# A change to a kernel

A Trainium2 kernel in raw Bass. Each change is traced through the code before it is run; then its result is given, and at the end why.

## The inputs

From the reference program:

~~~python
kernel_name = 'mk_adaln_attn_ffn_d1_seqx_r8_7fe160'
~~~

The reference program's inputs, by name, type and shape:

~~~text
x: float32 [128, 32, 512]
itok_B_0_15: int32 [128]
itok_B_8_3872: int32 [128]
L0_cond_weights: float32 [16, 32, 32]
L0_attn_Wq_c: float32 [192, 512]
L0_attn_bq_c: float32 [192]
L0_attn_Wq_up: float32 [6144, 192]
L0_attn_bq_up: float32 [6144]
L0_attn_Wkv_c: float32 [128, 512]
L0_attn_bkv_c: float32 [128]
L0_attn_Wkv_up: float32 [8192, 64]
L0_attn_bkv_up: float32 [8192]
L0_attn_Wo: float32 [512, 128]
L0_attn_bo: float32 [512]
L0_cond2_log_dt: float32 [32]
L0_cond2_C: float32 [32, 64, 2]
L0_cond2_log_A_real: float32 [32, 64]
L0_cond2_A_imag: float32 [32, 64]
L0_cond2_D: float32 [32]
L0_ffn_qweight: int32 [512, 384]
L0_ffn_weight_scale: float32 [512, 1]
L0_ffn_weight_zero_point: float32 [512, 1]
L0_ffn_bias: float32 [512]
~~~

## The kernel

This version passes the check below. Parts that the changes do not touch are left out, as marked.

~~~python
from contextlib import ExitStack
import math
import concourse.bass as bass
from concourse import mybir
F32 = mybir.dt.float32
F32R = mybir.dt.float32r
I32 = mybir.dt.int32
ALU = mybir.AluOpType
ACT = mybir.ActivationFunctionType
AX = mybir.AxisListType
P = 128
B, C, T = 128, 32, 512
NH = 32
QL, KVL, NOPE, ROPE, VH = 192, 64, 128, 64, 128
# ... lines 15 to 17 left out
TT = T // P
# ... lines 19 to 27 left out
GH = NH // 2
GP = GH // 2
NU = 2 * NS
NG = C // 4
# ... lines 32 to 36 left out
PI_HI = 6.28125
PI_MID = math.floor((2 * math.pi - PI_HI) * 2.0 ** 20) / 2.0 ** 20
PI_LO = 2 * math.pi - PI_HI - PI_MID
PI_IN = 3.1415925
LA, LC = 16, 32
# ... lines 42 to 52 left out
def f(ap):
    return ap.bitcast(F32)
def exp_begun(dve, chain, x, k, poly):
    chain(dve.tensor_scalar(x, x, -87.0, 88.3, ALU.max, ALU.min))
    chain(dve.tensor_scalar(k, x, LOG2E, MAGIC, ALU.mult, ALU.add))
    chain(dve.tensor_scalar(k, k, MAGIC, None, ALU.subtract))
    chain(dve.scalar_tensor_tensor(out=x, in0=k, scalar=-LN2_HI, in1=x, op0=ALU.mult, op1=ALU.add))
    chain(dve.scalar_tensor_tensor(out=x, in0=k, scalar=-LN2_LO, in1=x, op0=ALU.mult, op1=ALU.add))
    chain(dve.tensor_scalar(poly, x, 1.0 / math.factorial(8), None, ALU.mult))
    for c in range(7, 3, -1):
        chain(dve.scalar_tensor_tensor(out=poly, in0=poly, scalar=1.0 / math.factorial(c), in1=x,
                                       op0=ALU.add, op1=ALU.mult))
def exp_ended(dve, chain, x, k, e2, poly):
    for c in range(3, 0, -1):
        chain(dve.scalar_tensor_tensor(out=poly, in0=poly, scalar=1.0 / math.factorial(c), in1=x,
                                       op0=ALU.add, op1=ALU.mult))
# ... lines 69 to 71 left out
    chain(dve.scalar_tensor_tensor(out=k, in0=poly, scalar=1.0, in1=two_k, op0=ALU.add, op1=ALU.mult))
    chain(dve.tensor_tensor(poly, poly, two_k, ALU.mult))
    chain(dve.scalar_tensor_tensor(out=poly, in0=two_k, scalar=-1.0, in1=poly, op0=ALU.add, op1=ALU.add))
def reduce_angle(dve, chain, theta, k):
    chain(dve.tensor_scalar(k, theta, INV_2PI, MAGIC, ALU.mult, ALU.add))
    chain(dve.tensor_scalar(k, k, MAGIC, None, ALU.subtract))
    for part in (PI_HI, PI_MID, PI_LO):
        chain(dve.scalar_tensor_tensor(out=theta, in0=k, scalar=-part, in1=theta, op0=ALU.mult, op1=ALU.add))
    chain(dve.tensor_scalar(k, theta, INV_2PI, MAGIC, ALU.mult, ALU.add))
    chain(dve.tensor_scalar(k, k, MAGIC, -2 * math.pi, ALU.subtract, ALU.mult))
    chain(dve.tensor_tensor(theta, theta, k, ALU.add))
    chain(dve.tensor_scalar(theta, theta, -PI_IN, PI_IN, ALU.max, ALU.min))
class Map:
# ... lines 85 to 89 left out
    def tile(self, name, shape, dt=F32, at=None):
        n = 4 * math.prod(shape[1:])
        if at is None:
            at = self.room(-(-n // 32) * 32)
        return self.nc.alloc_sbuf_tensor_at(name, shape, dt, offset=at)
def build(nc, d, out):
    mem = Memory(nc)
    scratch_taps = [nc.dram_tensor(f"taps_scratch{n}", (C, KROW), F32, kind="Internal").ap() for n in range(3)]
    ps = mem.ctx.enter_context(nc.psum_tensor("ps", [P, 8, 512], F32))
# ... lines 99 to 104 left out
    bq_c, bkv_c, bv_sum, l_pos = columns[:, 0:2], columns[:, 2:3], columns[:, 3:4], columns[:, 4:5]
# ... lines 106 to 116 left out
    KB = 1024
# ... lines 118 to 131 left out
    mix = [t(f"mix{n}", [P, 2, P], at=at) for n, at in enumerate((mix_at, wcT_at + 5 * KB))]
    x_low = [t(f"x_low{n}", [P, 2, ST], F32R, at=at) for n, at in enumerate((x_at, h_at + 4 * KB))]
    x_raw = [t(f"x_raw{n}", [P, 2, ST], at=at) for n, at in enumerate((x_at, h_at + 4 * KB))]
    x_high = t("x_high", [P, TT, ST], F32R, at=qt_at + 16 * KB)
    feat = t("feat", [P, 4, 64 + FEAT], at=qt_at + 24 * KB)
    q_high, q_low = ([t(f"q_{part}{n}", [P, ST], F32R, at=(q_at + (2 * k + n) * 2 * KB if n < 2 else h_at + 2 * k * KB))
                      for n in (0, 2, 1)] for k, part in enumerate(("high", "low")))
# ... lines 139 to 146 left out
    o_sum = t("o_sum", [VH, C, B], at=o_at)
# ... lines 148 to 152 left out
    w_raw = [t(f"w_raw{g}", [P, 4 * QL + 4 * KVL], at=at) for g, at in enumerate(
# ... lines 154 to 159 left out
    block_row = t("block_row", [P, 1], at=zh_at + 384)
    row_in_block = t("row_in_block", [P, 1], at=zh_at + 416)
# ... lines 162 to 178 left out
    xk, xp, xr, inv, ang, kk, sin1, sin2, t1, t2, w_re, w_im, q_re, q_im = (
        small(n, [C, NMODE]) for n in "xk xp xr inv ang kk sin1 sin2 t1 t2 w_re w_im q_re q_im".split())
    par = small("par", [C, 4, 2 * NMODE])
    theta = o_sum[:, :, 64:128]
# ... lines 183 to 186 left out
    turns = o_sum[:, :, 48:64].rearrange("p (h x) c -> p h x c", x=4)
    R, RX, RW = 6, 4, 6
    sc_last = t("sc_last", [P, 4, 4 * (GH // 4), C], at=wcT_at)
    pT_last = [t(f"pT_last{n}", [P, 4, GH // 4, C], at=at + 2 * KB * (n % 2)) for n, at in
               enumerate((h_at + 4 * KB, h_at + 4 * KB, ph_at, ph_at))]
# ... lines 192 to 197 left out
    z_scale = t("z_scale", [P, TT], at=wcT_at + 11 * KB + 64)
    bits_of = t("bits_of", [P, 1], I32, at=wcT_at + 11 * KB + 96)
    unit_of = t("unit_of", [P, 1], at=wcT_at + 11 * KB + 128)
    bo_c, s_c, z_c, fb_c = (cols[:, k, :] for k in range(4))
    row_kind = t("row_kind", [P, 1], I32, at=zh_at + 448)
# ... lines 203 to 208 left out
    ones_r = t("ones_r", [P, P], F32R, at=m_at + 11 * KB)
# ... lines 210 to 212 left out
    x_t = [t(f"x_t{n}", [P, TT, 4, B], at=at) for n, at in enumerate((m_at + 24 * KB, sc_at, qt_at, qt_at + 8 * KB))]
    y = [t(f"y{n}", [P, TT, B], at=m_at + (32 + 2 * n) * KB) for n in range(2)]
    rest = [t(f"rest{n}", [P, 4, B], at=m_at + (36 + 2 * n) * KB) for n in range(RW)]
    x1_high = [t(f"x1_high{n}", [P, TT, 4, B], F32R, at=at) for n, at in enumerate((qt_at + 16 * KB, zh_at))]
    x1_low = [t(f"x1_low{n}", [P, TT, 4, B], F32R, at=at) for n, at in enumerate((qt_at + 24 * KB, zh_at + 8 * KB))]
    y_high = [t(f"y_high{n}", [P, TT, 4, B], F32R, at=wvT_at + 8 * n * KB) for n in range(2)]
    y_low = [t(f"y_low{n}", [P, TT, 4, B], F32R, at=zl_at + 8 * n * KB) for n in range(2)]
    y_sum = t("y_sum", [P, 4, B], at=c_at)
    y_pair = [t(f"y_pair{n}", [P, 2, B], at=c_at + (6 + n) * KB) for n in range(2)]
    sum_high = t("sum_high", [P, 4, B], F32R, at=c_at + 2 * KB)
    sum_low = t("sum_low", [P, 4, B], F32R, at=c_at + 4 * KB)
    o_high = [t(f"o_high{n}", [VH, 4, B], F32R, at=ph_at + 2 * n * KB) for n in range(2)]
# ... lines 225 to 241 stand in the diff
    w_in = [mem.sem(f"w_in{n}") for n in range(QUADS)]
    rope_in = [mem.sem(f"rope_in{n}") for n in range(QUADS)]
    gather_in = [mem.sem(f"gather_in{n}") for n in range(2)]
    ring_x = [mem.sem(f"ring_x{n}") for n in range(RX)]
    ring_toep = [mem.sem(f"ring_toep{n}") for n in range(R)]
    stored = [mem.sem(f"stored{n}") for n in range(RW)]
    BT, BS, BZ, BO, BX = 0, 2, 4, 6, 7
    ZBANK = ((BZ, BZ + 1, BX, BO), (BT, BT + 1, BZ, BZ + 1))
    LATE_ZBANK = ((BX, BZ, BZ + 1, BO), (BZ, BZ + 1, BT, BS))
    LAST_ZBANK = ((BT, BT + 1, BS, BS + 1), (BZ, BZ + 1, BX, BT))
    FOLD_BANK = (BT, BS)
    SBANK = (BS, BS + 1, BX, BT)
    FIRST_SBANK = (BT, BX, BS, BS + 1)
    WEIGHT_BANK = (BO, BO, BZ + 1, BO, BZ + 1, BO, BZ + 1, BZ)
    MIXED_BANK = (BX, BZ + 1, BZ)
    FEAT_BANK = (BS, BS + 1, BT + 1, BT)
    TAP_BANK = (BZ, BX)
    F_BANK, TOTAL_BANK = (2, 3, 7), BO
# ... lines 260 to 267 stand in the diff
    z_bank = lambda u, m_, b: (LAST_ZBANK if u == LAST else LATE_ZBANK if u == LAST - 1 else ZBANK)[m_][b]
    z_part = lambda tile, m_, b: tile[:, 4 * m_:4 * m_ + 4, :, 32 * b:32 * b + 32].rearrange("p a n c -> p n a c")
    z_made = lambda u, m_, b: ps[:, z_bank(u, m_, b), :].rearrange("p (n a c) -> p n a c", n=4, c=C)
    fold_bank = lambda u, j: FOLD_BANK[j // 2 % 2]
    run_of = lambda ap: ap.rearrange("p a b -> p (a b)")
    flat = lambda ap: ap.rearrange("p a n -> p (a n)")
    q_flat = lambda q: sc_last[:, q].rearrange("p a c -> p (a c)")
    EARLY = B - SB
    by_h = lambda n, hs: parT[:, n, hs].unsqueeze(2).unsqueeze(3).broadcast_to([P, HC, 4, LA])
# ... lines 277 to 280 left out
    def mixed_in(part):
        return ps[:, MIXED_BANK[part], :]
    with nc.Block() as block:
        @block.sync
        def _(sp):
# ... lines 286 to 313 left out
            for k in range(1, NS):
                load_x(k)
                if k == 5:
                    sp.wait_ge(s["taps_done"], 5)
                    for n, part in enumerate((taps_high, taps_low, taps)):
                        sp.dma_start(scratch_taps[n][:, KPAD:KPAD + T].rearrange("h (a c) -> a h c", a=LA),
                                     f(part) if n < 2 else part).then_inc(s["taps_stored"], 16)
            sp.wait_ge(s["kv_ready"], NS)
            sp.dma_start(qw[:], d["ffn_words"]).then_inc(s["ffn_in"], 16)
            sp.dma_start(len_i[:], d["itok_B_8_3872"].partition_broadcast(P)).then_inc(s["len_in"], 16)
            sp.dma_start(cols[:], d["columns"]).then_inc(s["cols_in"], 16)
            sp.dma_start(z_row[:], d["zero_row"].partition_broadcast(P)).then_inc(s["row_in"], 16)
            sp.dma_start(woT_raw[:], d["woT"]).then_inc(s["wo_in"], 16)
            def load_x1(g):
                sp.dma_start(x_t[g % RX][:], d["x_channels"][g]).then_inc(ring_x[g % RX], 16)
            def load_toep(c):
                for part, tile in ((0, toep_high[c % R]), (1, toep_low[c % R])):
                    src = bass.AP(scratch_taps[part].tensor, c * KROW, [[1, P], [1, (TT - 1) * P]])
# ... lines 332 to 334 left out
            def store(i):
                sp.wait_ge(s["res_done"], i + 1)
                sp.dma_start(out[i // 4, :, i % 4], rest[i % RW][:]).then_inc(stored[i % RW], 16)
# ... lines 338 to 349 left out
            for c in range(C + 6):
# ... lines 351 to 357 left out
                if c >= 8 and c % 4 == 0 and c // 4 + 2 < NG:
                    sp.wait_ge(s["rest_ended"], c - 4)
                    load_x1(c // 4 + 2)
            for n in range(RW):
                sp.wait_ge(stored[n], 16 * len(range(n, C, RW)))
        @block.gpsimd
        def _(pool):
            col = lambda ap: ap.rearrange("(p a) -> p a", a=1)
            pool.iota(l_pos[:], pattern=[[0, 1]], base=0, channel_multiplier=1,
# ... lines 367 to 369 left out
            pool.memset(block_of[:], 0.0).then_inc(s["blocks_ready"], 1)
            pool.wait_ge(s["blocks_ready"], 1)
            for b in range(4):
                pool.memset(block_of[32 * b:32 * b + 32, b:b + 1], 1.0).then_inc(s["blocks_ready"], 1)
            pool.wait_ge(s["ident_ready"], 1)
            pool.wait_ge(s["blocks_ready"], 5)
# ... lines 376 to 378 left out
            def gather(i):
                if i >= 2:
                    pool.wait_ge(s["mix_ready"], i - 1)
# ... lines 382 to 386 left out
            def masked(k):
                if k >= 1:
                    pool.wait_ge(s["kv_ready"], k)
                for j in range(2):
                    pool.wait_ge(gather_in[j], 32 * (k + 1))
                    pool.tensor_tensor(mix[j][:].rearrange("p g (b e) -> p g b e", b=4),
                                       gathered[j][:].unsqueeze(2).broadcast_to([P, 2, 4, C]),
                                       block_of[:].unsqueeze(1).unsqueeze(3).broadcast_to([P, 2, 4, C]),
                                       ALU.mult).then_inc(s["mix_ready"], 1)
            pool.wait_ge(s["row_ready"], 1)
            gather(0)
            gather(1)
            pool.wait_ge(s["blocks_ready"], 5)
# ... lines 400 to 412 left out
            def chain(ins):
                steps[0] += 1
                ins.then_inc(s["pool_step"], 1)
                pool.wait_ge(s["pool_step"], steps[0])
            def summed(k):
# ... lines 418 to 421 left out
                pool.tensor_tensor(o_sum[:, :, SB * k:SB * k + SB].rearrange("p c b -> p b c"), o_part[0][:], o_part[1][:],
# ... lines 423 to 435 left out
            def values_low(n):
                pool.wait_ge(s["wvT_high_done"], n + 1)
                pool.tensor_tensor(wvT_low[:, 4 * n:4 * n + 4, :], wvT_raw[:, 4 * n:4 * n + 4, :],
                                  f(wvT_high[:, 4 * n:4 * n + 4, :]), ALU.subtract).then_inc(s["wvT_done"], 1)
# ... lines 440 to 457 left out
            chain(pool.tensor_tensor(t1[:], t1[:], t2[:], ALU.subtract))
# ... lines 459 to 466 left out
            chain(pool.tensor_tensor(w_re[:], t1[:], t2[:], ALU.subtract))
# ... lines 468 to 488 left out
            pool.wait_ge(s["cols_in"], 16)
            chain(pool.tensor_scalar(z_scale[:], z_c, 0.0, 63.0, ALU.max, ALU.min))
            chain(pool.tensor_scalar(z_scale[:], z_scale[:], MAGIC, None, ALU.add))
            chain(pool.tensor_scalar(z_scale[:], z_scale[:], MAGIC, None, ALU.subtract))
            chain(pool.tensor_tensor(z_scale[:], z_scale[:], z_c, ALU.subtract))
            pool.tensor_tensor(z_scale[:], z_scale[:], s_c, ALU.mult).then_inc(s["z_scaled"], 1)
            pool.wait_ge(s["row_in"], 16)
            chain(pool.tensor_scalar(z_row[:], z_row[:], 0.0, 63.0, ALU.max, ALU.min))
            chain(pool.tensor_scalar(z_row[:], z_row[:], MAGIC, None, ALU.add))
            chain(pool.tensor_scalar(z_row[:], z_row[:], MAGIC, None, ALU.subtract))
            pool.wait_ge(s["len_in"], 16)
            chain(pool.tensor_copy(len_f[:], len_i[:]))
            for k in range(TT):
                pool.tensor_scalar(mask[:, k, :], len_f[:], l_pos[:, 0:1], float(P * k), ALU.subtract,
                                   ALU.is_gt).then_inc(s["mask_ready"], 1)
                pool.wait_ge(s["mask_ready"], k + 1)
            pool.wait_ge(s["t_ready"], GH * LAST)
            for k in range(TT):
                pool.wait_ge(s["wf_ready"], k + 1)
                pool.tensor_tensor(wfT[:, k, :], q_float[:, k, :], z_row[:], ALU.subtract).then_inc(s["wfT_done"], 1)
                pool.wait_ge(s["wfT_done"], k + 1)
            front(LAST - 1)
            pool.memset(f(ones_r[:]), 1.0).then_inc(s["ones_ready"], 1)
# ... lines 512 to 518 stand in the diff
                    pool.wait_ge(s["rest_begun"], i + 1)
                    pool.tensor_tensor(rest[i % RW][:], rest[i % RW][:], x_t[g % RX][:, n], ALU.add).then_inc(s["rest_ended"], 1)
                if c < C:
                    g, ch = c // 4, c % 4
                    pool.wait_ge(s["yh_done"], c + 1)
                    if g >= 2 and ch == 0:
                        pool.wait_ge(s["f_ready"], 4 * (g - 1))
                    pool.tensor_tensor(y_low[g % 2][:, :, ch, :], y[c % 2][:], f(y_high[g % 2][:, :, ch, :]),
                                       ALU.subtract).then_inc(s["yl_done"], 1)
                    pool.wait_ge(s["y_paired"], c + 1)
                    if g >= 1 and ch == 0:
                        pool.wait_ge(s["sum_low_done"], g)
                    pool.tensor_tensor(y_sum[:, ch, :], y_pair[c % 2][:, 0, :], y_pair[c % 2][:, 1, :],
                                       ALU.add).then_inc(s["y_summed"], 1)
        @block.tensor
        def _(pe):
# ... lines 535 to 545 left out
            def project_first():
                for tt in range(TT):
# ... lines 548 to 552 left out
                    for n in range(4):
                        mm = projected(0, n, tt, True)
                        if tt == TT - 1:
                            mm.then_inc(s["feat_ready"], 1)
            def project(k):
                u = 2 * k - 1
                for n in range(4):
# ... lines 560 to 567 left out
                    for tt in range(TT):
                        if n == 0:
                            pe.wait_ge(s["xl_done"], 4 * k + tt + 1)
                        mm = projected(k, n, tt, True)
                    mm.then_inc(s["feat_ready"], 1)
            def mix_features(k):
                pe.wait_ge(s["feat_done"], 4 * k + 4)
                pe.wait_ge(s["mix_ready"], 2 * k + 2)
# ... lines 576 to 578 left out
                for part, made in enumerate(("q_ready", "qca_ready", "kv_ready")):
                    for n in range(4):
                        mm = pe.matmul(mixed_in(part)[:, P * n:P * n + P], feat[:, n, P * part:P * part + P],
                                       mix[n // 2][:, n % 2, :], start=True, stop=True)
                    mm.then_inc(s[made], 1)
            def turn_latent(k):
                pe.wait_ge(s["kv_done"], k + 1)
                if k == 0:
                    pe.wait_ge(s["mb_done"], 2 * QUADS - 2)
                else:
                    pe.wait_ge(s["zl_done"], 16 * k)
                for g in range(4):
                    mm = pe.transpose(ps[:, BZ + 1, 64 * g:64 * g + 64], kv[0:64, g * P:(g + 1) * P], ident[0:64, 0:64])
                mm.then_inc(s["ct_ready"], 1)
            def products(g):
                pe.wait_ge(w_in[g], 32 if g == 0 else 16)
                if g == 1:
                    pe.wait_ge(s["mb_done"], 2)
# ... lines 597 to 600 left out
                elif g >= 2:
                    pe.wait_ge(s["mb_done"], 2 * (g - 1))
                bank = WEIGHT_BANK[g]
                for p in range(2):
                    for c in range(3):
                        for e in range(2):
                            j, part = 2 * p + e, (c + e) % 3
                            pe.matmul(ps[64 * e:64 * e + 64, bank, 64 * (3 * p + c):64 * (3 * p + c) + 64],
                                      w_raw[g][:, QL * j + 64 * part:QL * j + 64 * part + 64],
                                      w_raw[g][:, 4 * QL + KVL * j:4 * QL + KVL * (j + 1)], start=True, stop=True)
                for p in range(2):
                    for e in range(2):
                        j = 2 * p + e
                        mm = pe.matmul(ps[64 * e:64 * e + 64, bank, 384 + p:385 + p],
                                       w_raw[g][:, 4 * QL + KVL * j:4 * QL + KVL * (j + 1)],
                                       bq_n[:, 4 * g + j:4 * g + j + 1], start=True, stop=True)
                mm.then_inc(s["fold_ready"], 1)
            def turned_par():
                pe.wait_ge(s["par_ready"], 1)
                pe.wait_ge(s["mb_done"], 2 * QUADS - 4)
                for n in range(4):
                    mm = pe.transpose(ps[:, BO, n * C:(n + 1) * C], par[:, n, :], ident[0:C, 0:C])
                mm.then_inc(s["par_turned"], 1)
            def fold(u, j0, j1):
# ... lines 625 to 631 left out
                def both(j, weights, moving, c, start=False, stop=False):
                    for e in range(2):
                        rows = slice(64 * e, 64 * e + 64)
                        mm = pe.matmul(ps[:, fold_bank(u, j) + e, :], weights[rows, (GH * g + j) // 2, c, :],
                                       moving[c][rows, :], start=start, stop=stop)
                        if stop:
                            mm.then_inc(s["t_ready"], 1)
# ... lines 639 to 665 left out
            def scores(u, n):
# ... lines 667 to 677 left out
                for b in range(4):
                    tok = slice((4 * n + b) * C, (4 * n + b + 1) * C)
                    mm = pe.matmul(ps[32 * b:32 * b + 32, s_bank(u, n), :], kv[:, tok], qt[:, :, tok], start=True, stop=True)
                mm.then_inc(s["s_ready"], 1)
            def scores_last(q):
# ... lines 683 to 687 left out
                for n in range(4):
                    for b in range(4):
                        tok = slice((4 * n + b) * C, (4 * n + b + 1) * C)
                        mm = pe.matmul(ps[32 * b:32 * b + 32, LAST_SBANK[q], P * n:P * n + P], kv[:, tok],
                                       qt[:, 4 * q:4 * q + 4, tok], start=True, stop=True)
                mm.then_inc(s["s_ready"], 1)
            def value_block(u, m_, turned, probs):
                for n in range(4):
                    pe.wait_ge(s["turn_done"], turned(n))
                    for b in range(4):
                        rows = slice(32 * b, 32 * b + 32)
                        for e in range(2):
                            mm = pe.matmul(ps[64 * e:64 * e + 64, z_bank(u, m_, b), P * n:P * n + P], ctok[rows, n, :],
                                           probs(rows, n, e), start=True, stop=True)
                mm.then_inc(s["z_ready"], 1)
            def values(u, m_):
                v = u + 1
                if m_ == 0:
# ... lines 706 to 708 left out
                    if u == 0:
                        pe.wait_ge(s["parT_done"], 1)
                        pe.wait_ge(s["mb_done"], 2 * QUADS)
# ... lines 712 to 726 left out
            def values_last(h):
# ... lines 728 to 733 left out
                for q in (2 * h, 2 * h + 1):
                    pe.wait_ge(s["turn_done"], 4 * LAST + q + 1)
                    for n in range(4):
                        for b in range(4):
                            rows = slice(32 * b, 32 * b + 32)
                            for e in range(2):
                                o = P * n + 64 * (q % 2)
                                mm = pe.matmul(ps[64 * e:64 * e + 64, z_bank(LAST, h, b), o:o + 64], ctok[rows, n, :],
                                               pT_last[q][rows, n, e:4:2, :], start=True, stop=True)
                mm.then_inc(s["z_ready"], 1)
            def output(u, n):
# ... lines 745 to 749 left out
                for a in (2 * n, 2 * n + 1):
                    p = GP * g + a
                    mm = three(ps[:, BO, :], wvT_high[:, p, :], wvT_low[:, p, :], flat(z_high[:, a]), flat(z_low[:, a]),
                               a == 0, a == GP - 1 and u < LAST - 1)
                if n == 3:
                    mm.then_inc(s["out_done"], 1)
# ... lines 756 to 765 left out
            def output_last_low(half):
                pe.wait_ge(s["zl_done"], 8 * LAST + 4 + 2 * half + 2)
                part = lambda tile, a: tile[:, a, :, 64 * half:64 * half + 64]
                for a in range(4, GP):
                    mm = three(ps[:, BO, :].rearrange("p (n c) -> p n c", n=4)[:, :, 64 * half:64 * half + 64],
                               wvT_high[:, GP + a, :], wvT_low[:, GP + a, :], part(z_high, a), part(z_low, a),
                               False, half == 1 and a == GP - 1)
                if half == 1:
                    mm.then_inc(s["out_done"], 1)
            def tap_products(n):
# ... lines 776 to 780 left out
                for h in range(16 * n, 16 * n + 16):
                    mm = pe.matmul(ps[0:LA, TAP_BANK[n], (h % 16) * LC:(h % 16 + 1) * LC], g_t[:, h, :],
                                   theta[:, h, 2 * LA:NL], start=True, stop=True)
                mm.then_inc(s["taps_ready"], 1)
# ... lines 785 to 857 left out
            output_last_high()
            for half in range(2):
                output_last_low(half)
            def attention_out(g, tt):
                i = 4 * g + tt
                if tt == 0:
                    pe.wait_ge(s["ol_done"], g + 1)
                if i == 0:
                    pe.wait_ge(s["ol_early"], 1)
# ... lines 867 to 874 stand in the diff
            def convolved(c):
                g, ch, q = c // 4, c % 4, c % 2
                if ch == 0:
                    pe.wait_ge(s["x1_low_done"], 4 * g + 4)
                pe.wait_ge(ring_toep[c % R], 48 * (c // R + 1))
                if c >= 2:
                    pe.wait_ge(s["y_done"], c - 1)
                for e in range(TT - 1):
                    rows = slice(e * P, (e + 1) * P)
                    three(ps[:, 4 + q, e * P:T].rearrange("p (t b) -> p t b", b=B), toep_high[c % R][:, rows],
                          toep_low[c % R][:, rows], x1_high[g % 2][:, 0:TT - e, ch, :], x1_low[g % 2][:, 0:TT - e, ch, :],
                          e == 0, False)
                pe.matmul(ps[:, 4 + q, (TT - 1) * P:T], toep_far[c % R][:], x_t[g % RX][:, 0, ch, :], start=False,
                          stop=True).then_inc(s["conv_ready"], 1)
            def total(g):
                pe.wait_ge(s["sum_low_done"], g + 1)
                if g == 0:
                    pe.wait_ge(s["o_last"], 2)
                    pe.wait_ge(s["ones_ready"], 1)
                else:
# ... lines 895 to 901 stand in the diff
                if i == 0:
                    pe.wait_ge(s["wfT_done"], TT)
                if i < 3:
                    pe.wait_ge(s["x1_done"], i + 3)
                else:
                    pe.wait_ge(s["res_done"], i - 2)
# ... lines 908 to 934 stand in the diff
            act.dma_start(cond_rows[:], d["cond_rows"]).then_inc(s["cond_in"], 16)
            act.wait_ge(s["const_ready"], 2)
            act.copy(warm[:], ones[:])
            def x_rounded(k, tt):
                act.wait_ge(x_loaded[tt], 16 * (k + 1))
                if k >= 1:
                    act.wait_ge(s["s_ready"], 4 * (2 * k - 1) + 4)
                act.copy(x_high[:, tt, :], half_tile(x_raw, tt)).then_inc(s["xh_done"], 1)
            def feat_taken(k, n):
# ... lines 944 to 946 left out
            def projected_ab(k):
# ... lines 948 to 950 left out
                act.activation(q_high[0][:], mixed_in(0), ACT.Identity,
                               bias=bq_c[:, 0:1]).then_inc(s["q_high_done"], 1)
            def projected_ca(k):
                act.wait_ge(s["qca_ready"], k + 1)
                act.activation(q_high[2][:], mixed_in(1), ACT.Identity,
                               bias=bq_c[:, 1:2]).then_inc(s["q_high_done"], 1)
# ... lines 957 to 960 left out
            def projected_kv(k):
                act.wait_ge(s["kv_ready"], k + 1)
                act.activation(kv[:], mixed_in(2), ACT.Identity, bias=bkv_c[:, 0:1]).then_inc(s["kv_done"], 1)
# ... lines 964 to 984 left out
            def fold(u, j0, j1):
                if u == 0 and j0 == 0:
                    act.wait_ge(s["bias_in"], 16 * 6)
                for j in range(j0, j1):
# ... lines 989 to 991 left out
                    if u < 2 and j % 4 == 0:
                        act.wait_ge(s["mb_done"], 2 * (h // 4) + 2)
                    act.wait_ge(s["t_ready"], GH * u + j + 1)
                    act.activation(qt[:, j, :], ps[:, fold_bank(u, j) + j % 2, :], ACT.Identity,
                                   bias=m_bias[:, h:h + 1]).then_inc(s["qt_done"], 1)
# ... lines 997 to 1002 left out
            def values(u, m_, b0, b1):
                act.wait_ge(s["z_ready"], 2 * u + m_ + 1)
                if u == 0 and m_ == 0 and b0 == 0:
                    act.wait_ge(s["fold_ready"], QUADS)
                    act.wait_ge(s["taps_stored"], 48)
                    act.wait_ge(s["bias_done"], 1)
                    act.wait_ge(s["row_ready"], 1)
# ... lines 1010 to 1012 left out
            def part_taken(u):
                act.wait_ge(s["out_done"], u + 1)
                if u >= 2:
                    act.wait_ge(s["o_done"], u // 2)
                tile = o_part[u % 2][:].rearrange("p b c -> p (b c)")
                if u % 2 == 0:
                    act.activation(tile, ps[:, BO, :], ACT.Identity, bias=bv_sum[:, 0:1]).then_inc(s["part_done"], 1)
                else:
                    act.copy(tile, ps[:, BO, :]).then_inc(s["part_done"], 1)
            def output(n):
                first = SB * (NS - 1) + 8 * n
                act.activation(o_sum[:, :, first:first + 8].rearrange("p c b -> p b c"),
                               ps[:, BO, n * HT:(n + 1) * HT].rearrange("p (b c) -> p b c", b=8), ACT.Identity,
# ... lines 1026 to 1032 stand in the diff
                act.copy(woT_high[:], woT_raw[:]).then_inc(s["woT_high_done"], 1)
            for tt in range(TT):
                act.wait_ge(wc_in[tt], 16)
                act.copy(wcT_high[:, tt, :], wcT_raw[:, tt, :]).then_inc(s["wcT_high_done"], 1)
                x_rounded(0, tt)
            act.dma_start(bq_n[:], d["bq_nope"]).then_inc(w_in[0], 16)
            act.dma_start(m_bias[64:P, :], d["bq_rope"]).then_inc(s["bias_in"], 16)
            act.dma_start(bv_n[:], d["bv"]).then_inc(s["bias_in"], 16)
            act.dma_start(bq_c[:, 0:1], col(d["L0_attn_bq_c"][0:P])).then_inc(s["bias_in"], 16)
            act.dma_start(bq_c[0:64, 1:2], col(d["L0_attn_bq_c"][P:QL])).then_inc(s["bias_in"], 16)
# ... lines 1043 to 1146 left out
            act.copy(o_high[0][:, :, 0:EARLY], o_sum[:, 0:4, 0:EARLY]).then_inc(s["oh_early"], 1)
            act.wait_ge(s["out_done"], NU)
            act.activation(o_high[0][:, :, EARLY:].rearrange("p c b -> p b c"),
                           ps[:, BO, :].rearrange("p (b c) -> p b c", b=SB)[:, :, 0:4], ACT.Identity,
                           bias=bv_sum[:, 0:1]).then_inc(s["oh_done"], 1)
            act.wait_ge(s["ol_done"], 1)
            output(0)
            output(1)
            def split(g):
                if g >= 2:
                    act.wait_ge(s["a_ready"], 4 * (g - 1))
                if g == 1:
                    act.wait_ge(s["o_last"], 2)
                act.copy(o_high[g % 2][:], o_sum[:, 4 * g:4 * g + 4, :]).then_inc(s["oh_done"], 1)
            def x1_rounded(i):
                g, tt = i // 4, i % 4
                act.wait_ge(s["x1_done"], i + 1)
# ... lines 1164 to 1189 stand in the diff
                    act.wait_ge(s["y_done"], c + 1)
                    if g >= 2 and ch == 0:
                        act.wait_ge(s["f_ready"], 4 * (g - 1))
                    act.copy(y_high[g % 2][:, :, ch, :], y[c % 2][:]).then_inc(s["yh_done"], 1)
        @block.vector
        def _(dve):
            rows = lambda n: flat(sc[:, n]).rearrange("p (r c) -> p r c", c=C)
            stat = lambda n: row_stat[:, n, :]
            wide = lambda n: stat(n).unsqueeze(2).broadcast_to([P, 2 * GP, C])
            steps = [0]
            def chain(ins):
                steps[0] += 1
                ins.then_inc(s["step"], 1)
                dve.wait_ge(s["step"], steps[0])
            def x_rest(k, tt):
                dve.wait_ge(s["xh_done"], 4 * k + tt + 1)
                dve.tensor_tensor(half_tile(x_low, tt), half_tile(x_raw, tt), f(x_high[:, tt, :]), ALU.subtract).then_inc(s["xl_done"], 1)
            def projected_ab(k):
                dve.wait_ge(s["q_high_done"], 2 * k + 1)
                dve.scalar_tensor_tensor(out=q_low[0][:], in0=mixed_in(0), scalar=bq_c[:, 0:1],
                                         in1=f(q_high[0][:]), op0=ALU.add,
                                         op1=ALU.subtract).then_inc(s["q_done"], 1)
            def projected_ca(k):
                dve.wait_ge(s["q_high_done"], 2 * k + 2)
                dve.scalar_tensor_tensor(out=q_low[2][:], in0=mixed_in(1), scalar=bq_c[:, 1:2],
                                         in1=f(q_high[2][:]), op0=ALU.add,
                                         op1=ALU.subtract).then_inc(s["q_done"], 1)
# ... lines 1217 to 1220 left out
            def weights_low(g):
                pair = lambda tile, k: tile[:, 2 * g:2 * g + 2, :, 64 * k:64 * k + 64].rearrange("p a c n -> p (a c) n")
                dve.wait_ge(s["rope_high"], g + 1)
                dve.tensor_tensor(pair(m_low, 1), rope_raw[:, 2 * g:2 * g + 2].rearrange("p a c n -> p (a c) n"),
                                  f(pair(m_high, 1)), ALU.subtract)
                dve.wait_ge(s["fold_high"], g + 1)
                dve.tensor_tensor(pair(m_low, 0), ps[:, WEIGHT_BANK[g], 0:384].rearrange("p (a n) -> p a n", n=64),
                                  f(pair(m_high, 0)), ALU.subtract).then_inc(s["fold_done"], 1)
                for e in range(2):
                    dve.tensor_copy(m_bias[0:64, 4 * g + e:4 * g + 4:2],
                                    ps[64 * e:64 * e + 64, WEIGHT_BANK[g], 384:386]).then_inc(s["mb_done"], 1)
# ... lines 1232 to 1234 left out
            def below_max(u, n):
# ... lines 1236 to 1238 left out
                dve.tensor_tensor(rows(n), rows(n), wide(n), ALU.subtract).then_inc(s["sub_done"], 1)
# ... lines 1240 to 1248 left out
            def values(u, m_, b0, b1):
                for b in range(b0, b1):
                    dve.wait_ge(s["zh_done"], 8 * u + 4 * m_ + b + 1)
                    dve.tensor_tensor(z_part(z_low, m_, b), z_made(u, m_, b), f(z_part(z_high, m_, b)),
                                      ALU.subtract).then_inc(s["zl_done"], 1)
# ... lines 1254 to 1258 left out
            def angle_step(c, k):
# ... lines 1260 to 1268 left out
                if k == 3:
                    chain(dve.tensor_scalar(tu, tu, MAGIC, None, ALU.subtract))
                if 4 <= k < 7:
                    part = (PI_HI, PI_MID, PI_LO)[k - 4]
                    chain(dve.scalar_tensor_tensor(out=th, in0=tu, scalar=-part, in1=th, op0=ALU.mult, op1=ALU.add))
# ... lines 1274 to 1278 left out
                if k == 9:
                    chain(dve.tensor_scalar(tu, tu, MAGIC, -2 * math.pi, ALU.subtract, ALU.mult))
# ... lines 1281 to 1285 left out
            def angles(first, last):
                for i in range(first, last):
                    angle_step(i // 12, i % 12)
            def taps_taken(n):
                dve.wait_ge(s["taps_ready"], n + 1)
                dve.tensor_copy(taps[:, 16 * n:16 * n + 16, :],
                                ps[0:LA, TAP_BANK[n], :].rearrange("a (h c) -> a h c", c=LC)).then_inc(s["taps_done"], 1)
            dve.memset(busy[:], 1.0).then_inc(s["busy_ready"], 1)
            for b in range(4):
# ... lines 1295 to 1311 stand in the diff
            ea, dt = ek[:, 0:NMODE], ek[:, NMODE:NMODE + 1]
            dta_re, dta_im = par[:, 0, 0:NMODE], par[:, 1, 0:NMODE]
            for tt in range(TT):
                dve.wait_ge(s["wcT_high_done"], tt + 1)
                dve.tensor_tensor(wcT_low[:, tt, :], wcT_raw[:, tt, :], f(wcT_high[:, tt, :]),
                                  ALU.subtract).then_inc(s["wcT_done"], 1)
                x_rest(0, tt)
            for n in range(2, 4):
                dve.wait_ge(s["feat_ready"], n + 1)
# ... lines 1321 to 1323 left out
            dve.tensor_reduce(bv_sum[:], bv_n[:], AX.X, ALU.add).then_inc(s["bias_done"], 1)
# ... lines 1325 to 1361 left out
            for u in range(1, LAST):
# ... lines 1363 to 1370 left out
                if u == LAST - 1:
                    dve.wait_ge(s["ffn_in"], 16)
                    for k in range(TT):
                        dve.tensor_tensor(qw[:, k, :], qw[:, k, :], bits_of[:].broadcast_to([P, T]),
                                          ALU.bitwise_and).then_inc(s["bits_taken"], 1)
# ... lines 1376 to 1407 left out
                if u == 8:
# ... lines 1409 to 1414 left out
                    dve.tensor_tensor(taps_low, taps, f(taps_high), ALU.subtract).then_inc(s["taps_done"], 1)
# ... lines 1416 to 1418 left out
            def begun_last(q):
                n = 4 * LAST + q + 1
                if q == 0:
                    dve.wait_ge(s["wfT_done"], TT)
# ... lines 1423 to 1427 left out
                dve.tensor_tensor(last_rows(q), last_rows(q), last_wide(q), ALU.subtract).then_inc(s["sub_done"], 1)
# ... lines 1429 to 1439 left out
            dve.tensor_tensor(woT_low[:], woT_raw[:], f(woT_high[:]), ALU.subtract).then_inc(s["woT_done"], 1)
# ... lines 1441 to 1453 left out
            dve.wait_ge(s["oh_done"], 1)
            dve.scalar_tensor_tensor(out=o_low[0][:, :, EARLY:].rearrange("p c b -> p b c"),
                                     in0=ps[:, BO, :].rearrange("p (b c) -> p b c", b=SB)[:, :, 0:4],
                                     scalar=bv_sum[:, 0:1],
                                     in1=f(o_high[0][:, :, EARLY:]).rearrange("p c b -> p b c"), op0=ALU.add,
                                     op1=ALU.subtract).then_inc(s["ol_done"], 1)
            def split(g):
                dve.wait_ge(s["oh_done"], g + 1)
                dve.tensor_tensor(o_low[g % 2][:], o_sum[:, 4 * g:4 * g + 4, :], f(o_high[g % 2][:]),
                                  ALU.subtract).then_inc(s["ol_done"], 1)
            def x1_made(i):
                g, tt = i // 4, i % 4
                dve.wait_ge(s["a_ready"], i + 1)
                if tt == 0:
                    dve.wait_ge(ring_x[g % RX], 16 * (g // RX + 1))
                if i == 0:
                    dve.wait_ge(s["cols_in"], 16)
                x1 = run_of(x_t[g % RX][:, tt])
                dve.scalar_tensor_tensor(out=x1, in0=ps[:, a_bank(i), :], scalar=bo_c[:, tt:tt + 1], in1=x1, op0=ALU.add,
                                         op1=ALU.add).then_inc(s["x1_done"], 1)
            def x1_rest(i):
                g, tt = i // 4, i % 4
                dve.wait_ge(s["x1_high_done"], i + 1)
                dve.tensor_tensor(x1_low[g % 2][:, tt], x_t[g % RX][:, tt], f(x1_high[g % 2][:, tt]),
# ... lines 1478 to 1500 stand in the diff
                    if c >= 2:
                        dve.wait_ge(s["yl_done"], c - 1)
                    dve.tensor_tensor(y[c % 2][:], ps[:, 4 + c % 2, :].rearrange("p (t b) -> p t b", t=TT), mask[:],
                                      ALU.mult).then_inc(s["y_done"], 1)
                    dve.wait_ge(s["y_done"], c + 1)
                    if c >= 2:
                        dve.wait_ge(s["y_summed"], c - 1)
                    dve.tensor_tensor(y_pair[c % 2][:], y[c % 2][:, 0:2, :], y[c % 2][:, 2:4, :],
                                      ALU.add).then_inc(s["y_paired"], 1)
                if ch == 0 and 1 <= g <= NG:
                    dve.wait_ge(s["sum_high_done"], g)
                    dve.tensor_tensor(sum_low[:], y_sum[:], f(sum_high[:]), ALU.subtract).then_inc(s["sum_low_done"], 1)
                if c + AHEAD < C:
                    x1_rest(c + AHEAD)
# ... lines 1515 to 1519 left out
def kernel(**inputs):
# ... lines 1521 to 1530 left out
    laid["x_channels"] = turned(x).reshape(B, NG, 4, TT, P).transpose(1, 4, 3, 2, 0)
# ... lines 1532 to 1553 left out
    out = nc.dram_tensor("out_0", (NG, P, TT, 4, B), F32, kind="ExternalOutput").ap()
# ... lines 1555 to 1557 left out
~~~

## The check

Each version is built for the chip and then run in the instruction-level simulator with its race detector on. The run must end, and the outputs must be finite and agree with the reference within bounds. A version can fail by a data race, a semaphore race, a deadlock, NaN or inf, wrong values, a read of memory that it has not written, or a refusal by the build. The simulator fills memory that was never written with NaN and refuses most reads of bytes that still belong to an earlier tile. The race detector takes semaphore waits and drains, with what follows from them, as order. Queue order serves between TensorE's matmuls and transposes, except in the row-tile case below; on another engine it does not order a compute instruction's write after an earlier compute instruction's read, whatever the distance. It also counts as data races, when nothing orders them, two engines on one PSUM bank and 32-partition quadrant, reads included; two matmuls from different row tiles of one tiling mode into one bank and quadrant; and two Pool instructions in which different Q7 cores both read or both write the same 16 partitions, the cores being counted from each operand's start partition. A wait on an engine's compute instruction covers its earlier compute instructions. Most reads of SBUF or PSUM bytes last written under another tensor's name are refused, padding included.

## Change 1, to the kernel above

~~~diff
--- before.py
+++ after.py
@@ -225,17 +225,17 @@
     o_low = [t(f"o_low{n}", [VH, 4, B], F32R, at=ph_at + (4 + 2 * n) * KB) for n in range(2)]
     weight_names = ("busy_ready wv_in bias_in cond_in ident_ready const_ready wcT_high_done "
                     "wcT_done rope_high fold_ready fold_high fold_done wvT_high_done wvT_done "
-                    "block_rows row_step row_ready blocks_ready mix_ready bias_done mb_done").split()
+                    "block_rows row_ready blocks_ready mix_ready bias_done mb_done").split()
     attention_names = ("xh_done xl_done feat_ready feat_done q_ready kv_ready "
                        "qca_ready q_high_done q_crossed q_done q_copied kv_done ct_ready ct_done t_ready qt_done s_ready s_taken "
                        "max_done sub_done exp_done sum_done inv_done norm_done turn_done z_ready "
                        "zh_done zl_done out_done part_done o_done o_last qt_last").split()
     taps_names = ("ssm_in step ssm_const zero_ready sin_go sin_done par_ready par_turned parT_done turn_go turn_sin "
                   "decay_go decay_done pool_step gf_ready taps_ready taps_done taps_stored").split()
-    ffn_names = ("kind_step ffn_in wo_in len_in cols_in ones_ready row_in bits_taken wf_ready wfT_done mask_ready z_scaled oh_early ol_early "
+    ffn_names = ("ffn_in wo_in len_in cols_in ones_ready row_in bits_taken wf_ready wfT_done mask_ready z_scaled oh_early ol_early "
                  "woT_high_done woT_done").split()
     channel_names = ("oh_done ol_done a_ready x1_done x1_high_done x1_low_done conv_ready y_done y_paired y_summed yh_done yl_done "
-                     "sum_high_done sum_low_done total_ready rest_begun rest_ended f_ready res_done").split()
+                     "sum_high_done sum_low_done total_ready rest_begun rest_ended last_begun last_ended f_ready res_done").split()
     s = {n: mem.sem(n) for n in weight_names + attention_names + taps_names + ffn_names + channel_names}
     wc_in = [mem.sem(f"wc_in{n}") for n in range(TT)]
     x_loaded = [mem.sem(f"x_loaded{n}") for n in range(TT)]
@@ -260,8 +260,11 @@
     LAST_SBANK = (BX, BZ, BX, BT + 1)
     LAST = NU - 1
     AHEAD = 5
-    a_bank = lambda i: (0, 1, 2, 3, 7)[i] if i < AHEAD else (i - AHEAD) % 2
+    a_bank = lambda i: (0, 1, 2, 3, 7)[i] if i < 5 else (i - 5) % 2
     BUSY = 2
+    KIND_STEPS = 6
+    FIRST_A = 7
+    BY_DVE_LAST = (C - 2, C - 1)
     s_bank = lambda u, n: (FIRST_SBANK if u == 0 else SBANK)[n]
     BY_DVE = (GH - 3, GH - 1)
     qt_count = lambda u, j: GH * u + j - 2 * max(0, min(u, LAST) - 1) - (sum(h < j for h in BY_DVE) if 1 <= u < LAST else 0)
@@ -512,7 +515,12 @@
             pool.wait_ge(s["oh_early"], 1)
             pool.tensor_tensor(o_low[0][:, :, 0:EARLY], o_sum[:, 0:4, 0:EARLY], f(o_high[0][:, :, 0:EARLY]),
                                ALU.subtract).then_inc(s["ol_early"], 1)
-            for c in range(C + 5):
+            pool.wait_ge(s["oh_done"], 2)
+            pool.tensor_tensor(o_low[1][:], o_sum[:, 4:8, :], f(o_high[1][:]), ALU.subtract).then_inc(s["ol_done"], 1)
+            for i in range(2):
+                pool.wait_ge(s["x1_high_done"], i + 1)
+                pool.tensor_tensor(x1_low[0][:, i], x_t[0][:, i], f(x1_high[0][:, i]), ALU.subtract).then_inc(s["x1_low_done"], 1)
+            for c in range(C + 3):
                 i = c - 5
                 if i >= 0:
                     g, n = i // 4, i % 4
@@ -867,8 +875,8 @@
                     pe.wait_ge(s["woT_done"], 1)
                     pe.wait_ge(s["zl_done"], 8 * NU)
                     pe.wait_ge(s["s_taken"], 4 * NU)
-                if i >= AHEAD:
-                    pe.wait_ge(s["x1_done"], i - 1 if i >= AHEAD + 2 else i - AHEAD + 1)
+                if i >= 5:
+                    pe.wait_ge(s["x1_done"], i - 1 if i >= 7 else i - 4)
                 part = slice(tt * P, (tt + 1) * P)
                 three(ps[:, a_bank(i), :], woT_high[:, part], woT_low[:, part], run_of(o_high[g % 2][:]),
                       run_of(o_low[g % 2][:])).then_inc(s["a_ready"], 1)
@@ -895,7 +903,7 @@
                     pe.wait_ge(s["rest_begun"], 4 * g)
                 pe.matmul(ps[:, TOTAL_BANK, :], ones_r[:], run_of(sum_high[:]), start=True, stop=False)
                 pe.matmul(ps[:, TOTAL_BANK, :], ones_r[:], run_of(sum_low[:]), start=False, stop=True).then_inc(s["total_ready"], 1)
-            def through_ffn(g, n):
+            def ffn_high(g, n):
                 i = 4 * g + n
                 if n == 0:
                     pe.wait_ge(s["yh_done"], 4 * g + 4)
@@ -908,27 +916,34 @@
                 for k in range(TT):
                     pe.matmul(ps[:, F_BANK[i % 3], :], wfT[:, k, n * P:(n + 1) * P], run_of(y_high[g % 2][:, k]), start=(k == 0),
                               stop=False)
+            def ffn_low(g, n):
+                i = 4 * g + n
                 if n == 0:
                     pe.wait_ge(s["yl_done"], 4 * g + 4)
                 for k in range(TT):
                     mm = pe.matmul(ps[:, F_BANK[i % 3], :], wfT[:, k, n * P:(n + 1) * P], run_of(y_low[g % 2][:, k]), start=False,
                                    stop=(k == TT - 1))
                 mm.then_inc(s["f_ready"], 1)
-            for i in range(AHEAD):
+            for i in range(FIRST_A):
                 attention_out(i // 4, i % 4)
             for c in range(C):
                 g, ch = c // 4, c % 4
-                if c + AHEAD < C:
-                    attention_out((c + AHEAD) // 4, (c + AHEAD) % 4)
-                if g >= 1 and ch == 1:
-                    total(g - 1)
                 convolved(c)
                 if g >= 1:
-                    through_ffn(g - 1, ch)
-            through_ffn(NG - 1, 0)
+                    if ch == 1:
+                        total(g - 1)
+                    ffn_high(g - 1, ch)
+                    ffn_low(g - 1, ch)
+                if c + FIRST_A < C:
+                    attention_out((c + FIRST_A) // 4, (c + FIRST_A) % 4)
+            ffn_high(NG - 1, 0)
+            ffn_high(NG - 1, 1)
+            ffn_low(NG - 1, 0)
             total(NG - 1)
-            for n in range(1, 4):
-                through_ffn(NG - 1, n)
+            ffn_low(NG - 1, 1)
+            for n in range(2, 4):
+                ffn_high(NG - 1, n)
+                ffn_low(NG - 1, n)
         @block.scalar
         def _(act):
             col = lambda ap: ap.rearrange("(p a) -> p a", a=1)
@@ -1026,7 +1041,7 @@
                                bias=bv_sum[:, 0:1]).then_inc(s["o_last"], 1)
             def ffn_float(k):
                 act.wait_ge(s["bits_taken"], k + 1)
-                act.wait_ge(s["kind_step"], 5)
+                act.wait_ge(s["step"], KIND_STEPS)
                 act.activation(q_float[:, k, :], qw[:, k, :], ACT.Identity, scale=unit_of[:, 0:1]).then_inc(s["wf_ready"], 1)
             def wo_high():
                 act.wait_ge(s["wo_in"], 16)
@@ -1164,26 +1179,32 @@
                 if g >= 2 and tt == 0:
                     act.wait_ge(s["conv_ready"], 4 * (g - 1))
                 act.copy(x1_high[g % 2][:, tt], x_t[g % RX][:, tt]).then_inc(s["x1_high_done"], 1)
-            for i in range(TT):
+            def rest_slot(i):
+                if i >= RW:
+                    act.wait_ge(stored[i % RW], 16 * (i // RW))
+            split(1)
+            for i in range(AHEAD):
                 x1_rounded(i)
-            split(1)
-            x1_rounded(TT)
-            for c in range(C + 5):
+            for c in range(C + 3):
                 g, ch, i = c // 4, c % 4, c - 5
                 if ch == 0 and 1 <= g <= NG:
                     act.wait_ge(s["y_summed"], 4 * g)
                     if g >= 2:
                         act.wait_ge(s["total_ready"], g - 1)
                     act.copy(sum_high[:], y_sum[:]).then_inc(s["sum_high_done"], 1)
-                if ch == 1 and 2 <= g + 2 < NG:
+                if ch == 0 and 2 <= g + 2 < NG:
                     split(g + 2)
                 if i >= 0:
                     act.wait_ge(s["total_ready"], i // 4 + 1)
                     act.wait_ge(s["z_scaled"], 1)
-                    if i >= RW:
-                        act.wait_ge(stored[i % RW], 16 * (i // RW))
+                    rest_slot(i)
                     act.activation(run_of(rest[i % RW][:]), ps[:, TOTAL_BANK, :], ACT.Identity, bias=fb_c[:, i % 4:i % 4 + 1],
                                    scale=z_scale[:, i % 4:i % 4 + 1]).then_inc(s["rest_begun"], 1)
+                if c == C:
+                    for j in BY_DVE_LAST:
+                        rest_slot(j)
+                        act.activation(run_of(rest[j % RW][:]), run_of(x_t[(NG - 1) % RX][:, j % 4]), ACT.Identity,
+                                       bias=fb_c[:, j % 4:j % 4 + 1]).then_inc(s["last_begun"], 1)
                 if c + AHEAD < C:
                     x1_rounded(c + AHEAD)
                 if c < C:
@@ -1295,17 +1316,12 @@
                 dve.memset(block_row[32 * b:32 * b + 32, :], 32.0 * b).then_inc(s["block_rows"], 1)
             dve.wait_ge(s["const_ready"], 1)
             dve.wait_ge(s["block_rows"], 4)
-            dve.tensor_tensor(row_in_block[:], l_pos, block_row[:], ALU.subtract).then_inc(s["row_step"], 1)
-            dve.wait_ge(s["row_step"], 1)
-            dve.tensor_copy(row_kind[:], l_pos).then_inc(s["kind_step"], 1)
-            dve.wait_ge(s["kind_step"], 1)
-            dve.tensor_scalar(row_kind[:], row_kind[:], 3, None, ALU.bitwise_and).then_inc(s["kind_step"], 1)
-            dve.wait_ge(s["kind_step"], 2)
-            dve.tensor_scalar(unit_of[:], row_kind[:], 1.0, None, ALU.is_equal).then_inc(s["kind_step"], 1)
-            dve.wait_ge(s["kind_step"], 3)
-            dve.tensor_scalar(bits_of[:], unit_of[:], 4032.0 - 63.0, 63.0, ALU.mult, ALU.add).then_inc(s["kind_step"], 1)
-            dve.wait_ge(s["kind_step"], 4)
-            dve.tensor_scalar(unit_of[:], unit_of[:], 1.0 / 64.0 - 1.0, 1.0, ALU.mult, ALU.add).then_inc(s["kind_step"], 1)
+            chain(dve.tensor_tensor(row_in_block[:], l_pos, block_row[:], ALU.subtract))
+            chain(dve.tensor_copy(row_kind[:], l_pos))
+            chain(dve.tensor_scalar(row_kind[:], row_kind[:], 3, None, ALU.bitwise_and))
+            chain(dve.tensor_scalar(unit_of[:], row_kind[:], 1.0, None, ALU.is_equal))
+            chain(dve.tensor_scalar(bits_of[:], unit_of[:], 4032.0 - 63.0, 63.0, ALU.mult, ALU.add))
+            chain(dve.tensor_scalar(unit_of[:], unit_of[:], 1.0 / 64.0 - 1.0, 1.0, ALU.mult, ALU.add))
             dve.wait_ge(s["cond_in"], 16)
             dve.tensor_scalar(row_of[:], cond_rows[:], 32.0, row_in_block[:, 0:1], ALU.mult,
                               ALU.add).then_inc(s["row_ready"], 1)
@@ -1478,23 +1494,32 @@
                                   ALU.subtract).then_inc(s["x1_low_done"], 1)
             for i in range(TT):
                 x1_made(i)
-            for i in range(TT):
+            for i in range(2, TT):
                 x1_rest(i)
-            split(1)
             x1_made(TT)
             x1_rest(TT)
             dve.wait_ge(s["mask_ready"], TT)
             for c in range(C + 6):
                 g, ch, i = c // 4, c % 4, c - 6
+                if c == C + 2:
+                    dve.wait_ge(s["total_ready"], NG)
+                    for n, j in enumerate(BY_DVE_LAST):
+                        dve.wait_ge(s["last_begun"], n + 1)
+                        dve.scalar_tensor_tensor(out=run_of(rest[j % RW][:]), in0=ps[:, TOTAL_BANK, :],
+                                                 scalar=z_scale[:, j % 4:j % 4 + 1], in1=run_of(rest[j % RW][:]), op0=ALU.mult,
+                                                 op1=ALU.add).then_inc(s["last_ended"], 1)
                 if i >= 0:
-                    dve.wait_ge(s["rest_ended"], i + 1)
+                    if i in BY_DVE_LAST:
+                        dve.wait_ge(s["last_ended"], i - BY_DVE_LAST[0] + 1)
+                    else:
+                        dve.wait_ge(s["rest_ended"], i + 1)
                     dve.wait_ge(s["f_ready"], i + 1)
                     dve.scalar_tensor_tensor(out=run_of(rest[i % RW][:]), in0=ps[:, F_BANK[i % 3], :],
                                              scalar=s_c[:, i % 4:i % 4 + 1], in1=run_of(rest[i % RW][:]), op0=ALU.mult,
                                              op1=ALU.add).then_inc(s["res_done"], 1)
                 if c + AHEAD < C:
                     x1_made(c + AHEAD)
-                if ch == 2 and 2 <= g + 2 < NG:
+                if ch == 0 and 2 <= g + 2 < NG:
                     split(g + 2)
                 if c < C:
                     dve.wait_ge(s["conv_ready"], c + 1)
~~~

### Trace

1. Hunks in order.
 - Names: `row_step` and `kind_step` go; `last_begun` and `last_ended` come.
 - Constants: `a_bank` is written with 5; `KIND_STEPS` 6, `FIRST_A` 7, `BY_DVE_LAST` (30, 31).
 - Pool: takes `o_low[1]` (`ol_done`) and `x1_low[0]` tiles 0 and 1 (`x1_low_done`); its loop ends at C + 3.
 - PE: `attention_out` waits are rewritten; `through_ffn` is split; seven `attention_out` calls run ahead; the tail is reordered.
 - Scalar: waits `step` >= 6; `split(1)` moves first; splits move to ch 0; rests 30 and 31 are prepared from `x_t` under `last_begun`.
 - Vector: row-kind ops use `chain`; `x1_rest(0)`, `x1_rest(1)` and `split(1)` leave; at c = 34 it reads `TOTAL_BANK` for j = 30, 31.

2. Does `step` >= 6 cover `unit_of`? The Vector chain numbers row_in_block 1, row_kind 2 and 3, unit_of 4, bits_of 5, unit_of 6. The printed stretch before these has no chain call. Each chain waits for its own count, so increments cannot overtake one another. Count 6 is the final `unit_of` write. `row_in_block` is finished before `row_of` uses it. This closes.

3. A banks. Items 0..6 use banks 0, 1, 2, 3, 7, 0, 1. Item 5 waits `x1_done` >= 1 (item 0 evacuated) and item 6 waits 2. Item 7, in bank 0 after item 5, waits 6, exactly item 5's evacuation. Item 31, in bank 0 after 29, waits 30. The bank-2 and bank-3 users in the FFN still pass `pe.wait_ge(s["x1_done"], i + 3)` for i < 3: F item 0 needs item 2, item 1 needs item 3, item 2 in bank 7 needs item 4. This closes.

4. `ol_done` now has two incrementing engines. Vector makes count 1. Scalar passes `act.wait_ge(s["ol_done"], 1)` before `split(1)`, so Pool's `pool.wait_ge(s["oh_done"], 2)` follows count 1. Could Vector's `split(2)` increment precede Pool's? Vector first runs `x1_made(4)`, which waits `a_ready` >= 5; PE item 4 waits `ol_done` >= 2. Only Vector's first and Pool's one can make 2. The increments are therefore totally ordered, and this one closes.

5. `x1_low_done` also has two incrementing engines.
 - Pool: `for i in range(2)`, `wait_ge(x1_high_done, i + 1)`, subtract, `.then_inc(s["x1_low_done"], 1)`: tiles 0 and 1.
 - Vector: `for i in range(2, TT): x1_rest(i)` gives tiles 2 and 3; then `x1_made(TT)`, `x1_rest(TT)` gives tile 4, of group 1.
 - PE: `convolved(0)` waits `x1_low_done` >= 4 and reads `x1_low[0][:, 0:TT - e, 0, :]`, all four tiles at e = 0.
 Can tile 4's increment arrive before Pool's tile 1? `x1_made(4)` needs `a_ready` >= 5, hence `ol_done` >= 2, which Pool posts before its x1 loop, so it says nothing of tiles 0 and 1. `x1_rest(4)` needs `x1_high_done` >= 5, posted by Scalar after `x1_done` 5; Scalar waits for no `x1_low_done`. `mask_ready` is older Pool work and is awaited afterwards. Nothing holds tile 4 behind Pool.
 So Vector's 2, 3, 4 plus Pool's 0 make 4 while `x1_low[0][:, 1]` is unwritten. Alternatively Pool's 0 and 1 plus Vector's 2 and 3 make it. Different increment sets meet one wait. Only tile 5 is held back, since it follows Vector's wait on `conv_ready` 1. This is a semaphore race, and the read of tile 1 is unordered behind it.

6. Does a later wait repeat it? At g = 1 PE waits 8, and Vector's tile 8 is issued at c = 3 after `conv_ready` 4. Items 0..7 total 8, and `x1_rest(8)` could make an eighth without Pool's tile 1 only if Pool were very late. By c = 3 Vector has passed `dve.wait_ge(s["yl_done"], c - 1)`, which Pool posts after its x1 ops. Later waits close; the g = 0 wait stays open.

7. Deadlock around the start? Scalar `x1_rounded(4)` needs `x1_done` 5, Vector needs `x1_high_done` 3 and 4 first, which Scalar gives from `x1_done` 3 and 4. PE's seven items need `x1_done` 1 and 2 only. Scalar `split(2)` needs `a_ready` 4. No cycle appears. In the tail, `ffn_high(7, 1)` is i = 29 and waits `res_done` 27; Vector reaches item 26 at c = 32 without needing total 8, so this closes too.

8. Rests 30 and 31. Slots are 0 and 1; `rest_slot` waits 80 on each, after items 24 and 25 are stored. Scalar writes them before `last_begun`, Vector waits 1 then 2, and the `last_ended` counts 1 and 2 match items 30 and 31. `x_t[(NG - 1) % RX]` is slot 3, whose items 30 and 31 have been rounded from x1 earlier. The data is sound.

9. Who else reads `TOTAL_BANK` at that time? Scalar at c = 33 and 34 reads `ps[:, TOTAL_BANK, :]` for rests 28 and 29 after `total_ready` 8. Vector at c = 34 reads the same bank after `total_ready` 8 and `last_begun` 2. `last_begun` was posted at Scalar's c = 32, before those reads. Vector's last `rest_ended` wait was 28, from item 27. Scalar's `stored[4]` and `stored[5]` waits (64) concern items 22 and 23. Nothing orders the two readers. The Trainium skill's PSUM page says two engines on one bank and quadrant collide, reads included. This is a second fault, a bank conflict, at the end of the kernel.

10. Weighing. Both faults are properties of the printed waits. The count on `x1_low_done` is ambiguous at the very first convolution, where two engines post unordered increments and one wait needs 4 of 5 possible. The `TOTAL_BANK` reads are unordered only in the last group, much later. The first to be met is expected to be the semaphore race, with the PSUM bank data race as the alternative.

Verdict before the run: it fails with a semaphore race (chance of passing: 4 in 100).

### Result

The version failed with a semaphore race.

~~~text
SemaphoreRace: DVE (I-10614) increments semaphore 191:x1_low_done from 4 to 5 and is not ordered after PE (I-6634)'s wait for it >= 4, which can be met by Pool (I-830) (incremented it to 1), Pool (I-832) (incremented it to 2) and also by Pool (I-830) (incremented it to 1) and this update: on hardware the wait may pass after either.
~~~

## Trying a fix

Step 5 found this: DVE's 4-to-5 update of `x1_low_done` is `x1_rest(TT)`, PE's wait >= 4 is `convolved(0)`, and Pool's 1 and 2 are tiles 0 and 1. Vector must hold tile 4 behind all four counts. Step 9's unordered `TOTAL_BANK` readers are mended too.

~~~diff
--- before.py
+++ after.py
@@ -1498,4 +1498,5 @@
                 x1_rest(i)
             x1_made(TT)
+            dve.wait_ge(s["x1_low_done"], TT)
             x1_rest(TT)
             dve.wait_ge(s["mask_ready"], TT)
@@ -1504,4 +1505,5 @@
                 if c == C + 2:
                     dve.wait_ge(s["total_ready"], NG)
+                    dve.wait_ge(s["rest_begun"], BY_DVE_LAST[0])
                     for n, j in enumerate(BY_DVE_LAST):
                         dve.wait_ge(s["last_begun"], n + 1)
~~~

Before tile 4 only Pool's two and Vector's two increments exist, so count 4 means all four tiles, and the fifth follows the counted ones. Pool's tiles need only `x1_high_done` 2, so no cycle arises. `rest_begun` 30 puts Scalar's reads for rests 28 and 29 before Vector's; those need stores of items 22 and 23 only. A fault resting on left-out lines remains the risk. Chance of passing: 85 in 100.

The patched version passed the check.

The pass bears out the two waits together; neither was run alone, and nothing was run on a chip. The `x1_low_done` wait is a cure, but not the sole one: Vector "must hold" is too strong, as Pool could have its own semaphore. "need only `x1_high_done` 2" omits `oh_early` and `oh_done` 2; "stores of items 22 and 23 only" omits `total_ready`.

## Why change 1 failed

The deciding rule is the message's own: a wait must not be one that different increments can meet. Before the change Vector alone raised `x1_low_done`, in tile order, and Scalar alone read `TOTAL_BANK` for the rests.

A chip could be harmed (not run). The Trainium skill's overview says the engines are independent and ordered only by semaphores. PE could therefore read `x1_low[0][:, 1]` before Pool writes it.

The trace in hindsight. The forecast was right, by the true cause. Step 5 decided it: its set of Vector's 2, 3, 4 with Pool's 0 is the message's alternative. The result settles the choice that step 10 left between its two faults; step 5 itself had no doubt. Step 9's second fault was not reported by the failing run, so no run showed it, but its counts hold. The patched version closes it in the code with the wait for `rest_begun` 30. Step 2 rested on printed chain calls.

To carry over. When part of a tile series moves to a second engine but keeps its shared counting semaphore, list every increment that can arrive before each wait, including the next group's first one. The count is safe if each increment that the wait does not count is ordered behind all those that it counts, or behind the wait.
